# A change to a kernel

A Trainium2 kernel in Tile for eight cores. Each change is traced through the code before it is run; then its result is given, and at the end why.

## The inputs

From the reference program:

~~~python
kernel_name = 'mk_seq_postln_d1_jaxref_r4_cd425a'
~~~

The reference program's inputs, by name, type and shape, before any split over the cores:

~~~text
L0_attn_x: bfloat16 [8, 512, 256]
L0_attn_ln_w: bfloat16 [2, 256]
L0_attn_ln_b: bfloat16 [2, 256]
L0_attn_in_proj_w: bfloat16 [2, 1160, 256]
L0_attn_conv_w: bfloat16 [2, 640, 4]
L0_attn_conv_b: bfloat16 [2, 640]
L0_attn_dt_bias: bfloat16 [2, 8]
L0_attn_A_log: bfloat16 [2, 8]
L0_attn_D: bfloat16 [2, 8]
L0_attn_rms_w: bfloat16 [2, 512]
L0_attn_out_proj_w: bfloat16 [2, 256, 512]
L0_ffn_gate_w: bfloat16 [256, 8]
L0_ffn_gate_b: bfloat16 [8]
L0_ffn_w1: bfloat16 [8, 256, 2048]
L0_ffn_b1: bfloat16 [8, 2048]
L0_ffn_w2: bfloat16 [8, 1024, 256]
L0_ffn_b2: bfloat16 [8, 256]
~~~

## The kernel

This version passes the check below.

~~~python
import concourse.bass as bass
from concourse import mybir
from concourse import replica_groups as rg
F32 = mybir.dt.float32
F16 = mybir.dt.float16
BF16 = mybir.dt.bfloat16
ALU = mybir.AluOpType
ACT = mybir.ActivationFunctionType
EPS = 1e-5
CAP = 192
PRIO = 400
def input_shard_spec():
    return {"L0_attn_x": (("core_a", "core_b", "hbm"), None, None)}
def kernel(tc, ins, outs):
    nc = tc.nc
    V, S, G, T = nc.vector, nc.scalar, nc.gpsimd, nc.tensor
    out = outs[0]
    P = 128
    x_d = ins["L0_attn_x"]
    from contextlib import ExitStack
    with ExitStack() as es:
        cst = es.enter_context(tc.sbuf_pool(name="cst", bufs=1))
        sm = es.enter_context(tc.sbuf_pool(name="sm", bufs=2))
        aes = ExitStack()
        aw = aes.enter_context(tc.sbuf_pool(name="aw", bufs=1))
        wp = aes.enter_context(tc.sbuf_pool(name="wp", bufs=1))
        wk2 = aes.enter_context(tc.sbuf_pool(name="wk2", bufs=2))
        wk4 = aes.enter_context(tc.sbuf_pool(name="wk4", bufs=4))
        wk3 = aes.enter_context(tc.sbuf_pool(name="wk3", bufs=3))
        psM = aes.enter_context(tc.psum_pool(name="psM", bufs=2))
        psE = aes.enter_context(tc.psum_pool(name="psE", bufs=2))
        psS = aes.enter_context(tc.psum_pool(name="psS", bufs=1))
        xb = cst.tile([P, 4, 256], BF16, name="xb")
        nc.sync.dma_start(xb[:], x_d[0].rearrange("(c p) d -> p c d", p=P))
        wn, wdt, won = [], [], []
        rows = aw.tile([26, P], BF16, name="rows")
        cwr = aw.tile([10, 512], BF16, name="cwr")
        dtbr = aw.tile([1, 16], BF16, name="dtbr")
        AD = aw.tile([P, 2, 16], BF16, name="AD")
        def load_w(l):
            w_d = ins["L0_attn_in_proj_w"]
            wn.append(wp.tile([P, 9, 256], BF16, name=f"wn{l}"))
            wdt.append(wp.tile([8, 256], BF16, name=f"wdt{l}"))
            won.append(wp.tile([P, 2, 512], BF16, name=f"won{l}"))
            nc.sync.dma_start(wn[l][:, 4:9, :], w_d[l, 512:1152, :].rearrange("(j p) d -> p j d", p=P))
            nc.sync.dma_start(wdt[l][:], w_d[l, 1152:1160, :])
            nc.sync.dma_start(wn[l][:, 0:4, :], w_d[l, 0:512, :].rearrange("(j p) d -> p j d", p=P))
            nc.sync.dma_start(won[l][:], ins["L0_attn_out_proj_w"][l].rearrange("(j p) d -> p j d", p=P))
        nc.scalar.dma_start(rows[10:14, :], ins["L0_attn_ln_w"][:, :].rearrange("l (j p) -> (l j) p", p=P))
        nc.scalar.dma_start(rows[14:18, :], ins["L0_attn_ln_b"][:, :].rearrange("l (j p) -> (l j) p", p=P))
        nc.scalar.dma_start(rows[0:10, :], ins["L0_attn_conv_b"][:, :].rearrange("l (j p) -> (l j) p", p=P))
        nc.scalar.dma_start(rows[18:26, :], ins["L0_attn_rms_w"][:, :].rearrange("l (j p) -> (l j) p", p=P))
        nc.gpsimd.dma_start(cwr[:], ins["L0_attn_conv_w"][:, :, :].rearrange("l (j p) k -> (l j) (p k)", p=P))
        load_w(0)
        nc.gpsimd.dma_start(dtbr[:], ins["L0_attn_dt_bias"][:, :].rearrange("(o l) h -> o (l h)", o=1))
        nc.gpsimd.dma_start(AD[:, 0, :], ins["L0_attn_A_log"][:, :].flatten().partition_broadcast(P))
        nc.gpsimd.dma_start(AD[:, 1, :], ins["L0_attn_D"][:, :].flatten().partition_broadcast(P))
        load_w(1)
        gwb = cst.tile([P, 2, 8], BF16, name="gwb")
        nc.sync.dma_start(gwb[:], ins["L0_ffn_gate_w"][:, :].rearrange("(k p) e -> p k e", p=P))
        gbb = cst.tile([1, 8], BF16, name="gbb")
        nc.sync.dma_start(gbb[:], ins["L0_ffn_gate_b"][:].rearrange("(o e) -> o e", o=1))
        b1b = cst.tile([P, P], BF16, name="b1b")
        nc.sync.dma_start(b1b[:], ins["L0_ffn_b1"][:, :].rearrange("e (j p) -> (e j) p", p=P))
        b2b = cst.tile([8, 256], BF16, name="b2b")
        nc.sync.dma_start(b2b[:], ins["L0_ffn_b2"][:, :])
        w1s, w2s = [], []
        def load_expert(e, pool):
            w = pool.tile([P, 2, 2048], BF16, name=f"w1_{e}")
            nc.sync.dma_start(w[:], ins["L0_ffn_w1"][e].rearrange("(k p) f -> p k f", p=P))
            w1s.append(w)
            w = pool.tile([P, 8, 256], BF16, name=f"w2_{e}")
            nc.sync.dma_start(w[:], ins["L0_ffn_w2"][e].rearrange("(k p) f -> p k f", p=P))
            w2s.append(w)
        for e in range(6):
            load_expert(e, cst)
        nc.scalar.preload_act_table_set("natural_log_exp_and_others")
        wz = cst.tile([P, 256], F16, name="wz")
        V.memset(wz[:], 1.0)
        ones = cst.tile([P, P], F16, name="ones")
        V.memset(ones[:], 1.0)
        nhalf = cst.tile([P, 4], F32, name="nhalf")
        V.memset(nhalf[:], -0.5)
        epsT = cst.tile([P, 1], F32, name="epsT")
        V.memset(epsT[:], EPS)
        def sel(nm, op, pat, base, cm, dt=F16):
            t = cst.tile([P, P], dt, name=nm)
            G.affine_select(out=t[:], in_=ones[:], pattern=pat, compare_op=op, fill=0.0, base=base, channel_multiplier=cm)
            return t
        identb = sel("identb", ALU.is_equal, [[-1, P]], 0, 1, BF16)
        ident = sel("ident", ALU.is_equal, [[-1, P]], 0, 1)
        tri_inc = sel("tri_inc", ALU.is_ge, [[1, P]], 0, -1)
        tri_gt = sel("tri_gt", ALU.is_gt, [[-1, P]], 0, 1)
        tri_lt = sel("tri_lt", ALU.is_gt, [[1, P]], 0, -1)
        iotai = cst.tile([P, CAP], mybir.dt.int32, name="iotai")
        G.iota(iotai[:], pattern=[[1, CAP]], base=1, channel_multiplier=0)
        iota = cst.tile([P, CAP], F16, name="iota")
        G.tensor_copy(iota[:], iotai[:])
        gw = cst.tile([P, 2, 8], F16, name="gw")
        G.tensor_copy(gw[:], gwb[:])
        b1 = cst.tile([P, 8, 16], F32, name="b1")
        b2 = cst.tile([8, 256], F16, name="b2")
        G.tensor_copy(b2[:], b2b[:])
        vec = aw.tile([P, 26], F32, name="vec")
        cwf = aw.tile([P, 4, 10], F32, name="cwf")
        Aneg = aw.tile([P, 16], F32, name="Aneg")
        Dp = aw.tile([P, 2, 4], F32, name="Dp")
        BTs = []
        for i in range(2):
            t = aw.tile([P, 256], F16, name=f"BT{i}")
            V.memset(t[64:128, :], 0.0)
            BTs.append(t)
        pres = []
        for l in range(2):
            t = aw.tile([P, 5, 516], F16, name=f"pre{l}")
            V.memset(t[:, :, 0:4], 0.0)
            pres.append(t)
        WT = [aw.tile([P, 2, 1160], F16, name=f"WT{l}") for l in range(2)]
        WoT = [aw.tile([P, 4, 256], F16, name=f"WoT{l}") for l in range(2)]
        dconv = [aw.tile([P, 5, 4, P], F16, name=f"dconv{l}") for l in range(2)]
        dD = [aw.tile([P, 4, P], F16, name=f"dD{l}") for l in range(2)]
        def warm(ps, n, rhs=None):
            for _ in range(n):
                T.matmul(ps[:, 256:512], wz[:, 0:128], wz[:] if rhs is None else rhs, start=False, stop=True, skip_group_check=True)
        def prep_vec():
            ps = psM.tile([P, 26], BF16, name="mm", tag="mm")
            T.transpose(ps[:], rows[:], identb[0:26, 0:26])
            V.tensor_copy(vec[:], ps[:])
        def prep_cw():
            ps = psM.tile([P, 4, 10], BF16, name="mm", tag="mm")
            for k in range(4):
                T.transpose(ps[:, k, :], cwr[:].rearrange("r (p k) -> r k p", k=4)[:, k, :], identb[0:10, 0:10])
            V.tensor_copy(cwf[:], ps[:])
        def prep_b1():
            ps = psM.tile([P, P], BF16, name="mm", tag="mm")
            T.transpose(ps[:], b1b[:], identb[:])
            V.tensor_copy(b1[:].rearrange("p e j -> p (e j)"), ps[:])
        def prep_AD():
            S.activation(Aneg[:], AD[:, 0, :], ACT.Exp)
            G.tensor_scalar(Aneg[:], Aneg[:], -1.0, None, ALU.mult)
            for l in range(2):
                for hh in range(2):
                    G.tensor_copy(Dp[64 * hh:64 * hh + 64, l, :], AD[64 * hh:64 * hh + 64, 1, :].rearrange("p (l q two) -> p l q two", l=2, two=2)[:, l, :, hh])
        def prep_xbc(l):
            for k in range(2):
                ps = psM.tile([P, 5, P], BF16, name="mm", tag="mm")
                for j in range(5):
                    T.transpose(ps[:, j, :], wn[l][:, 4 + j, k * P:(k + 1) * P], identb[:])
                S.copy(WT[l][:, k, 512:1152], ps[:].rearrange("p a b -> p (a b)"))
            ps = psM.tile([P, 2, 8], BF16, name="mm", tag="mm")
            for k in range(2):
                T.transpose(ps[:, k, :], wdt[l][:, k * P:(k + 1) * P], identb[0:8, 0:8])
            S.copy(WT[l][:, :, 1152:1160], ps[:])
        def prep_z(l):
            for k in range(2):
                ps = psM.tile([P, 4, P], BF16, name="mm", tag="mm")
                for j in range(4):
                    T.transpose(ps[:, j, :], wn[l][:, j, k * P:(k + 1) * P], identb[:])
                S.copy(WT[l][:, k, 0:512], ps[:].rearrange("p a b -> p (a b)"))
        def prep_o(l):
            ps = psM.tile([P, 4, 256], BF16, name="mm", tag="mm")
            for j in range(4):
                for m in range(2):
                    T.transpose(ps[:, j, m * P:(m + 1) * P], won[l][:, m, j * P:(j + 1) * P], identb[:])
            for j in range(4):
                V.tensor_scalar(WoT[l][:, j, :], ps[:, j, :], vec[:, 18 + 4 * l + j:19 + 4 * l + j], None, ALU.mult)
        def prep_dconv(l, eng):
            for j in (4, 0, 1, 2, 3):
                for k in range(4):
                    eng.tensor_scalar(dconv[l][:, j, k, :], ident[:], cwf[:, k, 5 * l + j:5 * l + j + 1], None, ALU.mult)
        def prep_dD(l, eng):
            for j in range(4):
                eng.tensor_scalar(dD[l][:, j, :], ident[:], Dp[:, l, j:j + 1], None, ALU.mult)
        x1T = cst.tile([P, 2, 512], F16, name="x1T")
        hn = [cst.tile([P, 4, 256], F32, name=f"hn{l}") for l in range(2)]
        hx = cst.tile([P, 4, 256], F32, name="hx")
        hs = [xb, hn[0]]
        res = [xb, hx]
        x1h = cst.tile([P, 4, 256], F16, name="x1h")
        Ps0 = cst.tile([P, 4, 2 * CAP], F16, name="Ps0")
        xg0 = cst.tile([P, 2, 2 * CAP], F16, name="xg0")
        gmv = cst.tile([P, 4, 2], F32, name="gmv")
        grs = cst.tile([P, 4], F32, name="grs")
        lg = cst.tile([P, 4, 8], F32, name="lg")
        m8 = cst.tile([P, 4, 8], F32, name="m8")
        mk = cst.tile([P, 4, 8], F16, name="mk")
        posm = cst.tile([P, 4, 8], F32, name="posm")
        posB = cst.tile([P, 4, 8], F32, name="posB")
        st = {}
        def ln2(src, c0, dst, tag, pool):
            bs = sm.tile([P, 2, 6], F32, name="bs" + tag)
            mv = sm.tile([P, 2, 2], F32, name="mv" + tag)
            rs = sm.tile([P, 2], F32, name="rs" + tag)
            for c in range(2):
                V.bn_stats(bs[:, c, :], src[:, c0 + c, :])
                V.bn_aggr(mv[:, c, :], bs[:, c, :])
            if pool:
                V.tensor_scalar(rs[:], mv[:, :, 1], EPS, None, ALU.add)
                G.tensor_tensor(rs[:], rs[:], nhalf[:, 0:2], ALU.pow)
            else:
                S.activation(rs[:], mv[:, :, 1], ACT.Ln, bias=epsT[:])
                S.activation(rs[:], rs[:], ACT.Exp, scale=-0.5)
            for c in range(2):
                V.tensor_scalar(dst(c), src[:, c0 + c, :], mv[:, c, 0:1], rs[:, c:c + 1], ALU.subtract, ALU.mult)
        def A_steps(l, g):
            D = st[(l, g)] = {}
            hps, hpt = (psE, "pe") if (l, g) == (1, 1) else (psM, "mm")
            c0 = 2 * g
            def a0():
                u = D["u"] = wk2.tile([P, 2, 256], F16, name="u")
                ln2(hs[l], c0, lambda c: u[:, c, :], "a", (l, g) == (1, 1))
            def a1():
                uT = D["uT"] = wk2.tile([P, 2, 256], F16, name="uT")
                pst = hps.tile([P, 4, 2, P], F16, name=hpt, tag=hpt)
                ps = pst[:, 0:2]
                if l + g == 1:
                    for k in range(6):
                        T.transpose(pst[:, 3, 1, :], ident[:], ident[:])
                for k in range(2):
                    for c in range(2):
                        T.transpose(ps[:, k, c, :], D["u"][:, c, k * P:(k + 1) * P], ident[:])
                for k in range(2):
                    w, b = vec[:, 10 + 2 * l + k:11 + 2 * l + k], vec[:, 14 + 2 * l + k:15 + 2 * l + k]
                    if (k == 0 and (l, g) != (1, 0)) or (l, g) == (1, 1):
                        V.tensor_scalar(uT[:, k, :], ps[:, k].rearrange("p c t -> p (c t)"), w, b, ALU.mult, ALU.add)
                    else:
                        S.activation(uT[:, k, :], ps[:, k].rearrange("p c t -> p (c t)"), ACT.Identity, bias=b, scale=w)
            def a2():
                pst = psS.tile([P, 512], F32, name="sm", tag="sm")
                ps = pst[:, 0:16].rearrange("p (c h) -> p c h", c=2)
                for c in range(2):
                    T.matmul(ps[:, c, :], ones[0:1, :], dtbr[:, 8 * l:8 * l + 8], start=(c == 0), stop=False, skip_group_check=True)
                    for k in range(2):
                        T.matmul(ps[:, c, :], D["uT"][:, k, c * P:(c + 1) * P], WT[l][:, k, 1152:1160], start=False, stop=(k == 1), skip_group_check=True)
                D["pdt"] = ps
            def a2s():
                ps = D["pdt"]
                ab = sm.tile([P, 2, 8], F32, name="ab")
                S.activation(ab[:], ps, ACT.Abs)
                S.activation(ab[:], ab[:], ACT.Exp, scale=-1.0)
                S.activation(ab[:], ab[:], ACT.Ln, bias=1.0)
                dt = D["dt"] = wk2.tile([P, 2, 8], F32, name="dt")
                V.scalar_tensor_tensor(dt[:], ps, 0.0, ab[:], ALU.max, ALU.add)
                dA = sm.tile([P, 2, 8], F32, name="dA")
                V.tensor_tensor(dA[:], dt[:], Aneg[:, 8 * l:8 * l + 8].unsqueeze(1).broadcast_to([P, 2, 8]), ALU.mult)
                dAh = D["dAh"] = wk2.tile([P, 2, 8], F16, name="dAh")
                V.tensor_scalar(dAh[:], dA[:], -30000.0, None, ALU.max)
                Wt = D["Wt"] = [wk3.tile([P, 8, P], F16, name="Wt") for _ in range(2)]
                for c in range(2):
                    for eng, o in ((V, slice(0, 4)), (V if (l, g, c) == (1, 1, 0) else G, slice(4, 8))):
                        eng.tensor_tensor(Wt[c][:, o], tri_inc[:].unsqueeze(1).broadcast_to([P, 4, P]),
                                          dAh[:, c, o].unsqueeze(2).broadcast_to([P, 4, P]), ALU.mult)
            def a3(js):
                def f():
                    ps = hps.tile([P, 2, 256], F32, name=hpt, tag=hpt)
                    n = len(js)
                    for i, j in enumerate(js):
                        for k in range(2):
                            T.matmul(ps[:, i, :], WT[l][:, k, 512 + j * P:512 + (j + 1) * P], D["uT"][:, k, :], start=(i == 0 and k == 0), stop=(k == 1), skip_group_check=True)
                    (S.copy if js[0] == 0 or l == 1 else V.tensor_copy)(pres[l][:, js[0]:js[0] + n, 4 + 256 * g:260 + 256 * g], ps[:, 0:n, :])
                return f
            def a4():
                ps = psS.tile([P, 2, 8], F32, name="sm", tag="sm")
                T.matmul(ps[:].rearrange("p c h -> p (c h)"), tri_gt[:], D["dAh"][:].rearrange("p c h -> p (c h)"), start=True, stop=True)
                de = D["de"] = wk2.tile([P, 2, 8], F16, name="de")
                S.activation(de[:], ps[:], ACT.Exp)
                D["L"] = [wk4.tile([P, 8, P], F16, name="L") for _ in range(2)]
                D["E"] = wk2.tile([P, 2, 4, P], F16, name="E")
                D["El"] = wk2.tile([P, 2, 4, 1], F32, name="El")
            def a5(c, q):
                def f():
                    ps = psE.tile([P, 4, P], F32, name="pe", tag="pe")
                    T.matmul(ps[:], tri_gt[:], D["Wt"][c][:, 4 * q:4 * q + 4, :], start=True, stop=True)
                    S.activation(D["L"][c][:, 4 * q:4 * q + 4, :], ps[:], ACT.Exp)
                return f
            def a5e(c):
                def f():
                    ps = psE.tile([P, 4, P], F32, name="pe", tag="pe")
                    for hh in range(2):
                        T.matmul(ps[64 * hh:64 * hh + 64], ones[:, 0:64], D["Wt"][c][:].rearrange("p (q two) t -> p q two t", two=2)[:, :, hh, :], start=True, stop=True, skip_group_check=True)
                    S.activation(D["E"][:, c], ps[:], ACT.Exp)
                    S.activation(D["El"][:, c], ps[:, :, P - 1:P], ACT.Exp)
                return f
            def a6(js):
                def f():
                    if js[0] == 4:
                        D["xT"] = wk2.tile([P, 4, 256], F16, name="xT")
                        D["CC"] = wk2.tile([P, 256], F16, name="CC")
                        D["BT"] = BTs[g]
                    ps = psE.tile([P, 2, 256], F32, name="pe", tag="pe") if js[0] == 2 and (l == 0 or g == 1) else psM.tile([P, 2, 256], F32, name="mm", tag="mm")
                    for i, j in enumerate(js):
                        for k in range(4):
                            T.matmul(ps[:, i, :], dconv[l][:, j, k, :], pres[l][:, j, 256 * g + 1 + k:256 * g + 257 + k], start=(i == 0 and k == 0), stop=(k == 3), skip_group_check=True)
                    for i, j in enumerate(js):
                        cb = vec[:, 5 * l + j:5 * l + j + 1]
                        if j < 4:
                            S.activation(D["xT"][:, j, :], ps[:, i, :], ACT.Silu, bias=cb)
                        else:
                            S.activation(D["BT"][0:64, :], ps[0:64, i, :], ACT.Silu, bias=cb[0:64])
                            S.activation(D["CC"][64:128, :], ps[64:128, i, :], ACT.Silu, bias=cb[64:128])
                            (G if (l, g) == (1, 0) else V).tensor_copy(D["CC"][0:64, :], D["CC"][64:128, :])
                return f
            def a7(jp):
                def f():
                    if jp == 0:
                        D["zs"] = wk2.tile([P, 4, 256], F16, name="zs")
                    ps = psM.tile([P, 2, 256], F32, name="mm", tag="mm")
                    for i in range(2):
                        j = 2 * jp + i
                        for k in range(2):
                            T.matmul(ps[:, i, :], WT[l][:, k, j * P:(j + 1) * P], D["uT"][:, k, :], start=(i == 0 and k == 0), stop=(k == 1), skip_group_check=True)
                    S.activation(D["zs"][:, 2 * jp:2 * jp + 2, :], ps[:], ACT.Silu)
                return f
            def hp(f):
                def g():
                    with tc.high_priority(offset=PRIO):
                        f()
                return g
            H = dict(ln=hp(a0), uT=hp(a1), dt=hp(a2), sp=hp(a2s), p4=a3((4,)), p01=a3((0, 1)), p23=a3((2, 3)), de=a4)
            C = dict(L=[a5(0, 0), a5(0, 1), a5(1, 0), a5(1, 1)], E=[a5e(0), a5e(1)], bc=a6((4,)), x=[a6((0, 1)), a6((2, 3))], z=[a7(0), a7(1)])
            return H, C
        def B_pre(l, g):
            D = st[(l, g)]
            def p0():
                px = psS.tile([P, 2, 4, P], F16, name="px", tag="px")
                for cc in range(2):
                    for j in range(4):
                        T.transpose(px[:, cc, j, :], D["xT"][:, j, cc * P:cc * P + P], ident[:])
                pb = psS.tile([P, 2, P], F16, name="pbt", tag="py" if (l, g) == (1, 0) else "sm")
                for cc in range(2):
                    T.transpose(pb[:, cc, :], D["BT"][:, cc * P:cc * P + P], ident[:])
                xdt = D["xdt"] = wk2.tile([P, 2, 8, 64], F16, name="xdt")
                Bt = D["Bt"] = wk2.tile([P, 2, 64], F16, name="Bt")
                (V.tensor_copy if (l, g) == (1, 0) else S.copy)(Bt[:], pb[:, :, 0:64])
                D["xdd"] = []
                for cc in range(2):
                    V.tensor_tensor(xdt[:, cc], px[:, cc].rearrange("p a (b q) -> p (a b) q", q=64),
                                    D["dt"][:, cc, :].unsqueeze(2).broadcast_to([P, 8, 64]), ALU.mult)
                    if 2 * g + cc < 3:
                        xdd = wk2.tile([P, 8, 64], F16, name="xdd")
                        G.tensor_tensor(xdd[:], xdt[:, cc], D["de"][:, cc, :].unsqueeze(2).broadcast_to([P, 8, 64]), ALU.mult)
                        D["xdd"].append(xdd)
            def p1():
                pg = psE.tile([P, 2, P], F32, name="pe", tag="pe") if (l, g) == (1, 1) else psS.tile([P, 2, P], F32, name="pg", tag="pb")
                for cc in range(2):
                    T.matmul(pg[:, cc, :], D["BT"][:, cc * P:cc * P + P], D["CC"][:, cc * P:cc * P + P], start=(cc == 0), stop=True, skip_group_check=True)
                Gm = wk2.tile([P, 2, P], F16, name="Gm")
                V.tensor_tensor(Gm[:], pg[:], tri_inc[:].unsqueeze(1).broadcast_to([P, 2, P]), ALU.mult)
                D["M"] = []
                for cc in range(2):
                    M = wk2.tile([P, 8, P], F16, name="M")
                    V.tensor_tensor(M[:], D["L"][cc][:], Gm[:, cc, :].unsqueeze(1).broadcast_to([P, 8, P]), ALU.mult)
                    D["M"].append(M)
                    if 2 * g + cc > 0:
                        (V if (l, g) == (1, 1) else G).tensor_tensor(D["E"][:, cc], D["E"][:, cc], D["CC"][:, cc * P:cc * P + P].unsqueeze(1).broadcast_to([P, 4, P]), ALU.mult)
            return [p0, p1]
        def B_steps(l, g, cc):
            D = st[(l, g)]
            c = 2 * g + cc
            cs = slice(cc * P, cc * P + P)
            R = {}
            def b2():
                py = R["py"] = (psE.tile([P, 4, P], F32, name="pe", tag="pe") if (g, cc) == (1, 1) else psS.tile([P, 4, P], F32, name="py", tag="py"))
                for q in range(4):
                    T.matmul(py[:, q, :], dD[l][:, q, :], D["xT"][:, q, cs], start=(q == 0), stop=False, skip_group_check=True)
                if c > 0:
                    S0 = st[(l, "S")]
                    for h in range(8):
                        o = slice((h % 2) * 64, (h % 2) * 64 + 64)
                        T.matmul(py[o, h // 2, :], S0[o, h // 2, :], D["E"][o, cc, h // 2, :], start=False, stop=False, skip_group_check=True)
            def b3():
                py = R["py"]
                for h in range(8):
                    o = (h % 2) * 64
                    T.matmul(py[o:o + 64, h // 2, :], D["xdt"][:, cc, h, :], D["M"][cc][:, h, :], start=False, stop=True, skip_group_check=True)
                if cc == 0:
                    D["yz"] = wk2.tile([P, 4, 256], F16, name="yz")
                def state():
                    if c < 3:
                        pS = psS.tile([P, 4, 64], F32, name="pb", tag="pb")
                        for hh in range(2):
                            T.matmul(pS[64 * hh:64 * hh + 64], D["Bt"][:, cc, :], D["xdd"][cc][:].rearrange("p (q two) x -> p q two x", two=2)[:, :, hh, :], start=True, stop=True, skip_group_check=True)
                        Sn = wk2.tile([P, 4, 64], F16, name="Sn")
                        if c == 0:
                            V.tensor_copy(Sn[:], pS[:])
                        else:
                            tmp = wk2.tile([P, 4, 64], F32, name="tmp")
                            (G if (l, g) == (1, 1) else V).tensor_tensor(tmp[:], st[(l, "S")][:], D["El"][:, cc].broadcast_to([P, 4, 64]), ALU.mult)
                            V.tensor_tensor(Sn[:], pS[:], tmp[:], ALU.add)
                        st[(l, "S")] = Sn
                def prod():
                    V.tensor_tensor(D["yz"][:, :, cs], py[:], D["zs"][:, :, cs], ALU.mult)
                    sq = R["sq"] = wk2.tile([P, 4, P], BF16, name="sq")
                    if (l, g) == (1, 1):
                        S.activation(sq[:], D["yz"][:, :, cs], ACT.Square)
                    else:
                        V.tensor_tensor(sq[:], D["yz"][:, :, cs], D["yz"][:, :, cs], ALU.mult)
                for f in ((prod, state) if (l, g) == (1, 1) else (state, prod)):
                    f()
            def b4():
                pqt = psS.tile([P, 512], F32, name="sm", tag="sm")
                pq = pqt[:, 0:1]
                if (l, g) == (1, 1):
                    warm(pqt, 2)
                for j in range(4):
                    T.matmul(pq, R["sq"][:, j, :], ones[:, 0:1], start=(j == 0), stop=(j == 3), skip_group_check=True)
                rr = sm.tile([P, 1], F32, name="rr")
                V.tensor_scalar(rr[:], pq, 1.0 / 512.0, EPS, ALU.mult, ALU.add)
                G.tensor_tensor(rr[:], rr[:], nhalf[:, 0:1], ALU.pow)
                R["rr"] = rr
            def b5():
                rr = R["rr"]
                po = psS.tile([P, 256], F32, name="pb", tag="pb")
                for j in range(4):
                    T.matmul(po[:], D["yz"][:, j, cs], WoT[l][:, j, :], start=(j == 0), stop=(j == 3))
                V.scalar_tensor_tensor(hn[l][:, c, :], po[:], rr[:], res[l][:, c, :], ALU.mult, ALU.add)
                if l == 0:
                    G.tensor_tensor(hx[:, c, :], hn[0][:, c, :], xb[:, c, :], ALU.add)
            def b45():
                b4()
                b5()
            return [b2, b3, b45, b4, b5]
        def G_steps(c):
            ya = hn[1][:, c, :]
            def ga():
                bs = sm.tile([P, 6], F32, name="gbs")
                V.bn_stats(bs[:], ya)
                V.bn_aggr(gmv[:, c, :], bs[:])
                S.activation(grs[:, c:c + 1], gmv[:, c, 1:2], ACT.Ln, bias=epsT[:])
                S.activation(grs[:, c:c + 1], grs[:, c:c + 1], ACT.Exp, scale=-0.5)
            def gb():
                V.tensor_scalar(x1h[:, c, :], ya, gmv[:, c, 0:1], grs[:, c:c + 1], ALU.subtract, ALU.mult)
            def g1():
                ps = psE.tile([P, 8, P], F16, name="pe", tag="pe")
                for k in range(3 if c < 2 else 8):
                    T.transpose(ps[:, 7, :], ident[:], ident[:])
                for k in range(2):
                    T.transpose(ps[:, k, :], x1h[:, c, k * P:(k + 1) * P], ident[:])
                S.copy(x1T[:, :, c * P:(c + 1) * P], ps[:, 0:2, :])
                pgt = psM.tile([P, 512], F32, name="mm", tag="mm")
                pg = pgt[:, 0:8]
                T.matmul(pg, ones[0:1, :], gbb[:], start=True, stop=False, skip_group_check=True)
                warm(pgt, 2 if c < 2 else 3)
                for k in range(2):
                    T.matmul(pg, x1T[:, k, c * P:(c + 1) * P], gw[:, k, :], start=False, stop=(k == 1), skip_group_check=True)
                st[("pg", c)] = pg
            def g2():
                pg = st[("pg", c)]
                V.max(m8[:, c, :], pg)
                V.tensor_scalar(mk[:, c, :], pg, m8[:, c, 1:2], None, ALU.is_ge)
                if c < 2:
                    V.tensor_copy(lg[:, c, :], pg)
            def g3():
                ppt = psS.tile([P, 512], F32, name="px", tag="px")
                pp = ppt[:, 0:8]
                if c < 2:
                    warm(ppt, 2)
                for i in range(c):
                    T.matmul(pp, ones[:], mk[:, i, :], start=(i == 0), stop=False, skip_group_check=True)
                T.matmul(pp, tri_lt[:], mk[:, c, :], start=(c == 0), stop=True, skip_group_check=True)
                V.scalar_tensor_tensor(posm[:, c, :], pp, 1.0, mk[:, c, :], ALU.add, ALU.mult)
            def g4():
                if c < 2:
                    g3()
                for i in range(2):
                    V.tensor_scalar(Ps0[:, c, i * CAP:(i + 1) * CAP], iota[:], posm[:, c, i:i + 1], None, ALU.is_equal)
                if c == 0:
                    st["gat"] = [psS.tile([P, 512], F32, name="py", tag="py"), psS.tile([P, 512], F32, name="pb", tag="pb")]
                for k in range(2):
                    T.matmul(st["gat"][k][:, 0:2 * CAP], x1h[:, c, k * P:(k + 1) * P], Ps0[:, c, :], start=(c == 0), stop=(c == 3), skip_group_check=True)
                if c == 3:
                    fin = psE.tile([P, 512], F32, name="pe", tag="pe")
                    for n, rhs in ((8, mk[:, 3, :].unsqueeze(1).broadcast_to([P, 16, 8])), (5, Ps0[:, 3, 0:P])):
                        for _ in range(n):
                            T.matmul(fin[:, 0:P], wz[:, 0:P], rhs, start=True, stop=True, skip_group_check=True)
                if c == 3:
                    silu_set()
                    V.tensor_copy(xg0[:, 0, :], st["gat"][0][:, 0:2 * CAP])
                    S.copy(xg0[:, 1, :], st["gat"][1][:, 0:2 * CAP])
                if c > 1:
                    V.tensor_copy(lg[:, c, :], st[("pg", c)])
                if c == 3:
                    V.tensor_copy(posB[:], posm[:])
            return dict(a=ga, b=gb, t=g1, m=g2, s=g3, p=g4)
        def merge(a, b):
            i = 0
            for n, f in enumerate(a):
                f()
                while i < len(b) and (i + 1) * len(a) <= (n + 1) * len(b):
                    b[i]()
                    i += 1
            for f in b[i:]:
                f()
        def exp_set():
            nc.scalar.preload_act_table_set("natural_log_exp_and_others")
        def silu_set():
            nc.scalar.preload_act_table_set("silu_and_others")
        def run(*fs):
            for f in fs:
                f()
        order = tc.manual_schedule(engines={mybir.EngineType.Activation})
        with order:
            (H0, C0), (H1, C1) = A_steps(0, 0), A_steps(0, 1)
            wps = psS.tile([P, 512], F32, name="py", tag="py")
            T.matmul(wps[:], ones[:], wz[:, 0:1].broadcast_to([P, 512]), start=True, stop=True, skip_group_check=True)
            warm(wps, 18)
            H0["ln"]()
            warm(wps, 6, st[(0, 0)]["u"][:, 0, :])
            prep_vec()
            prep_cw()
            H1["ln"]()
            H0["uT"]()
            warm(wps, 6, st[(0, 0)]["uT"][:, 0, :])
            prep_AD()
            prep_xbc(0)
            run(H0["dt"], H0["sp"], H0["p4"], H0["p01"], H0["p23"], H0["de"])
            prep_dconv(0, V)
            prep_dD(0, V)
            run(H1["uT"], *C0["L"][:2], H1["dt"], H1["sp"], *C0["L"][2:], *C0["E"], H1["p4"], H1["p01"], H1["p23"], H1["de"])
            prep_z(0)
            prep_o(0)
            run(*C1["L"], *C1["E"], silu_set, C0["bc"], *C0["x"], *C0["z"])
            Bp, B0, B1 = B_pre(0, 0), B_steps(0, 0, 0), B_steps(0, 0, 1)
            run(Bp[1], Bp[0], C1["bc"], B0[0], C1["x"][0], B0[1], C1["x"][1], B0[2], *C1["z"], exp_set)
            prep_xbc(1)
            run(*B1[:3])
            prep_dconv(1, V)
            prep_dD(1, V)
            (H2, C2), (H3, C3) = A_steps(1, 0), A_steps(1, 1)
            Bp, B0, B1 = B_pre(0, 1), B_steps(0, 1, 0), B_steps(0, 1, 1)
            run(H2["ln"], Bp[0], Bp[1], H2["uT"], B0[0], H2["dt"], H2["sp"], B0[1], H2["p4"], H2["p01"], H2["p23"], H2["de"], B0[2], *B1[:3])
            prep_z(1)
            prep_o(1)
            run(*C2["L"], *C2["E"], silu_set)
            Bp, B0, B1 = B_pre(1, 0), B_steps(1, 0, 0), B_steps(1, 0, 1)
            with tc.manual_schedule(engines={mybir.EngineType.PE, mybir.EngineType.DVE}):
                run(H3["ln"], C2["bc"], C2["x"][0], H3["uT"], C2["x"][1], C2["z"][0], H3["dt"], Bp[1], C2["z"][1])
                run(Bp[0], exp_set, H3["sp"], B0[0], H3["p4"], H3["p01"], H3["p23"], H3["de"], B0[1])
            run(*C3["L"], *C3["E"], silu_set, C3["bc"], B0[2], *B1[:2], *C3["x"])
            prep_b1()
            Bp3, B2, B3 = B_pre(1, 1), B_steps(1, 1, 0), B_steps(1, 1, 1)
            Gs = [G_steps(c) for c in range(4)]
            run(Bp3[0], B1[2], *C3["z"], exp_set)
            run(Bp3[1], Gs[0]["a"])
            G0, G1, G2, G3 = Gs
            with tc.manual_schedule(engines={mybir.EngineType.DVE}):
                run(B2[0], B2[1], G1["a"], G0["b"], B3[0], G1["b"], G0["t"], B3[1], G0["m"], B2[3], G1["t"], B2[4], B3[3], G2["a"], G1["m"], B3[4],
                    G3["a"], G2["b"], G0["p"], G3["b"], G2["t"], G3["t"], G1["p"], G2["m"], G3["m"], G2["s"], G2["p"], G3["s"], G3["p"])
        aes.close()
        wk = es.enter_context(tc.sbuf_pool(name="moe", bufs=1))
        wk2 = es.enter_context(tc.sbuf_pool(name="moe2", bufs=2))
        wk3 = es.enter_context(tc.sbuf_pool(name="moe3", bufs=4))
        psH = es.enter_context(tc.psum_pool(name="psH", bufs=4))
        psG = es.enter_context(tc.psum_pool(name="psG", bufs=2))
        psO = es.enter_context(tc.psum_pool(name="psO", bufs=1))
        for e in (6, 7):
            load_expert(e, wk)
        Ps = [Ps0] + [wk.tile([P, 4, 2 * CAP], F16, name=f"Ps{p}") for p in range(1, 4)]
        Pw = [wk.tile([P, 4, 2 * CAP], F16, name=f"Pw{p}") for p in range(4)]
        def slots(p):
            for c in range(4):
                for i in range(2):
                    e = 2 * p + i
                    V.tensor_scalar(Ps[p][:, c, i * CAP:(i + 1) * CAP], iota[:], posB[:, c, e:e + 1], None, ALU.is_equal)
        def wslots(p):
            for c in range(4):
                for i in range(2):
                    e = 2 * p + i
                    G.tensor_scalar(Pw[p][:, c, i * CAP:(i + 1) * CAP], iota[:], posB[:, c, e:e + 1], Wg[:, c, e:e + 1], ALU.is_equal, ALU.mult)
        acct = [psO.tile([P, 2, 256], F32, name=f"acc{g}") for g in range(2)]
        acc = [acct[c // 2][:, c % 2, :] for c in range(4)]
        xgs, pts, ats, yws = {}, {}, {}, {}
        def gather(p):
            xg = wk2.tile([P, 2, 2 * CAP], F16, name="xg")
            for k in range(2):
                ps = psG.tile([P, 2 * CAP], F32, name="gt", tag="gt")
                for c in range(4):
                    T.matmul(ps[:], x1h[:, c, k * P:(k + 1) * P], Ps[p][:, c, :], start=(c == 0), stop=(c == 3))
                (V.tensor_copy if k == 0 else S.copy)(xg[:, k, :], ps[:])
            xgs[p] = xg
        def ptrans(p):
            pt = wk2.tile([P, 3, 4, P], F16, name="pt")
            for hf in range(2):
                ps = psG.tile([P, 6, P], F16, name="gt", tag="gt")
                for i in range(6):
                    b, c = divmod(hf * 6 + i, 4)
                    T.transpose(ps[:, i, :], Pw[p][:, c, b * P:(b + 1) * P], ident[:])
                (V.tensor_copy if hf == 0 else S.copy)(pt[:].rearrange("p b c t -> p (b c) t")[:, hf * 6:hf * 6 + 6, :], ps[:])
            pts[p] = pt
        def w1(p, i, fs):
            e = 2 * p + i
            if p not in ats:
                ats[p] = wk2.tile([P, 8, 2 * CAP], BF16, name="at")
            o = slice(i * CAP, (i + 1) * CAP)
            for f in fs:
                ps = psH.tile([P, 2, CAP], F32, name="h", tag="h")
                for g in range(2):
                    col = (1 - g) * 1024 + f * P
                    for k in range(2):
                        T.matmul(ps[:, g, :], w1s[e][:, k, col:col + P], xgs[p][:, k, o], start=(g == 0 and k == 0), stop=(k == 1), skip_group_check=True)
                sg = wk3.tile([P, CAP], BF16, name="sg")
                S.activation(sg[:], ps[:, 0, :], ACT.Silu, bias=b1[:, e, 8 + f:9 + f])
                V.scalar_tensor_tensor(ats[p][:, f, o], ps[:, 1, :], b1[:, e, f:f + 1], sg[:], ALU.add, ALU.mult)
        def w2(p, last=False):
            yw = wk2.tile([P, 3, 256], BF16, name="yw")
            at = ats[p]
            for b in range(3):
                ps = psH.tile([P, 256], F32, name="y", tag="h")
                if b == 1:
                    for i in range(2):
                        for f in range(8):
                            T.matmul(ps[64 * i:64 * i + 64, :], at[:, f, P + 64 * i:P + 64 * i + 64], w2s[2 * p + i][:, f, :],
                                     start=(f == 0), stop=(f == 7), skip_group_check=True)
                else:
                    for f in range(8):
                        T.matmul(ps[:], at[:, f, b * P:(b + 1) * P], w2s[2 * p + b // 2][:, f, :], start=(f == 0), stop=(f == 7))
                (V.tensor_copy if b == 1 else S.copy)(yw[:, b, :], ps[:])
            yws[p] = yw
        def scatter(p):
            order = [(b, c) for b in range(3) for c in range(4)]
            if p == 3:
                order = [(0, 0), (0, 1), (1, 0), (1, 1), (0, 2), (2, 0), (2, 1), (0, 3), (1, 2), (1, 3), (2, 2), (2, 3)]
            for b, c in order:
                T.matmul(acc[c], pts[p][:, b, c, :], yws[p][:, b, :], start=False, stop=(p == 3 and b == 2), skip_group_check=True)
        with tc.manual_schedule(engines={mybir.EngineType.PE, mybir.EngineType.Activation, mybir.EngineType.Pool}):
            xgs[0] = xg0
            for c in range(4):
                T.matmul(acc[c], ident[:], x1h[:, c, :], start=(c % 2 == 0), stop=False, skip_group_check=True)
            mid = sm.tile([P, 4, 1], F32, name="mid")
            V.tensor_tensor(mid[:], m8[:, :, 0:1], m8[:, :, 1:2], ALU.add)
            ex = sm.tile([P, 4, 8], F32, name="ex")
            V.scalar_tensor_tensor(ex[:], mid[:].broadcast_to([P, 4, 8]), -0.5, lg[:], ALU.mult, ALU.add)
            S.activation(ex[:], ex[:], ACT.Tanh)
            V.tensor_scalar(ex[:], ex[:], 0.5, 0.5, ALU.mult, ALU.add)
            Wg = sm.tile([P, 4, 8], F32, name="Wg")
            V.tensor_tensor(Wg[:], ex[:], mk[:], ALU.mult)
            Wgh = sm.tile([P, 4, 8], F16, name="Wgh")
            V.tensor_copy(Wgh[:], Wg[:])
            ppt = psG.tile([P, 512], F32, name="pp", tag="gt")
            pp = ppt[:, 0:8]
            for c in range(4):
                T.matmul(pp, ones[:], mk[:, c, :], start=(c == 0), stop=(c == 3), skip_group_check=True)
            mxf = sm.tile([P, 1], F32, name="mxf")
            V.tensor_reduce(mxf[:], pp, mybir.AxisListType.X, ALU.max)
            mxi = sm.tile([P, 1], mybir.dt.int32, name="mxi")
            V.tensor_copy(mxi[:], mxf[:])
            wslots(0)
            slots(1)
            pwt = psG.tile([8, 4, P], F16, name="pwt", tag="gt")
            w1(0, 0, range(0, 2))
            for c in range(4):
                T.transpose(pwt[:, c, :], Wgh[:, c, :], ident[:])
            WgT = sm.tile([8, 4, P], F16, name="WgT")
            S.copy(WgT[:], pwt[:])
            w1(0, 0, range(2, 4))
            for c in range(4):
                T.matmul(acc[c], WgT[:, c, :], b2[:], start=False, stop=False, skip_group_check=True)
            for p in range(4):
                w1(p, 0, range(4, 8))
                if p == 0:
                    over = nc.values_load(mxi[0:1, 0:1], min_val=0, max_val=512)
                w1(p, 1, range(0, 4))
                if p < 3:
                    gather(p + 1)
                w1(p, 1, range(4, 8))
                ptrans(p)
                if p < 3:
                    if p < 2:
                        slots(p + 2)
                    wslots(p + 1)
                if p == 3:
                    nc.scalar.preload_act_table_set("natural_log_exp_and_others")
                w2(p)
                if p < 3:
                    w1(p + 1, 0, range(0, 4))
                scatter(p)
            with tc.If(over > CAP):
                Wov = wk.tile([P, 4, 8], F32, name="Wov")
                V.tensor_scalar(Wov[:], posm[:], float(CAP), None, ALU.is_gt)
                V.tensor_tensor(Wov[:], Wov[:], Wg[:], ALU.mult)
                for e in range(8):
                    for c in range(4):
                        at = wk.tile([P, 8, P], BF16, name="ato")
                        for f in range(8):
                            ps = psH.tile([P, 2, P], F32, name="h", tag="h")
                            for g in range(2):
                                col = (1 - g) * 1024 + f * P
                                for k in range(2):
                                    T.matmul(ps[:, g, :], w1s[e][:, k, col:col + P], x1T[:, k, c * P:(c + 1) * P], start=(g == 0 and k == 0), stop=(k == 1), skip_group_check=True)
                            sg = wk3.tile([P, P], BF16, name="sg")
                            S.activation(sg[:], ps[:, 0, :], ACT.Silu, bias=b1[:, e, 8 + f:9 + f])
                            V.scalar_tensor_tensor(at[:, f, :], ps[:, 1, :], b1[:, e, f:f + 1], sg[:], ALU.add, ALU.mult)
                        ps = psH.tile([P, 256], F32, name="y", tag="h")
                        for f in range(8):
                            T.matmul(ps[:], at[:, f, :], w2s[e][:, f, :], start=(f == 0), stop=(f == 7))
                        yo = wk.tile([P, 256], F32, name="yo")
                        V.tensor_scalar(yo[:], ps[:], Wov[:, c, e:e + 1], None, ALU.mult)
                        V.tensor_tensor(acc[c], acc[c], yo[:], ALU.add)
                nc.scalar.preload_act_table_set("natural_log_exp_and_others")
        obs = [wk.tile([P, 256], BF16, name=f"ob{c}") for c in range(4)]
        every = [wk.tile([P, 8, 256], BF16, name=f"every{c}") for c in range(4)]
        bs, mv, rs = ([wk.tile([P, n], F32, name=f"o{t}{c}") for c in range(4)] for n, t in ((6, "bs"), (2, "mv"), (1, "rs")))
        with tc.manual_schedule(engines={mybir.EngineType.DVE, mybir.EngineType.Activation}):
            for g in range(2):
                for c in (2 * g, 2 * g + 1):
                    V.bn_stats(bs[c][:], acc[c])
                    V.bn_aggr(mv[c][:], bs[c][:])
                    S.activation(rs[c][:], mv[c][:, 1:2], ACT.Ln, bias=epsT[:])
                    S.activation(rs[c][:], rs[c][:], ACT.Exp, scale=-0.5)
                for c in (2 * g, 2 * g + 1):
                    V.tensor_scalar(obs[c][:], acc[c], mv[c][:, 0:1], rs[c][:], ALU.subtract, ALU.mult)
        o_d = out[:, :, :].rearrange("r (c p) d -> p r c d", p=P)
        with tc.collective(replica_groups=[list(range(8))], shared_outs=[t[:] for t in every], sems=4) as cc:
            for arm in tc.SwitchCoreId([mybir.EngineType.Pool, mybir.EngineType.SP, mybir.EngineType.Activation], n=128):
                rank = arm.logical % 8
                base = arm.logical - rank
                root = rg.PhysicalAddress.from_phys(rg.logical_to_physical_core_id(base))
                for c in range(4):
                    cc.remote_dma(every[c][:, rank, :], obs[c][:], remote_sem=cc.sems[c],
                                  pid=root.pnc, routing_id=root.rid, dma_engine_mask=rg.get_dma_mask_from_physical(arm.pa.phys, root.phys))
                if rank == 0:
                    total = sum(rg.get_dma_mask_from_physical(rg.logical_to_physical_core_id(base + r), root.phys).bit_count() for r in range(8))
                    for c in range(4):
                        cc.wait_inc(cc.sems[c], total, acquire=[every[c][:]])
                        (nc.sync if c % 2 == 0 else nc.scalar).dma_start(out=o_d[:, :, c, :], in_=every[c][:])
~~~

## The check

Each version is built for the chip and then run in the instruction-level simulator with its race detector on. The run must end, and the outputs must be finite and agree with the reference within bounds. A version can fail by a data race, a semaphore race, a deadlock, NaN or inf, wrong values, a read of memory that it has not written, or a refusal by the build. The simulator fills memory that was never written with NaN and refuses most reads of bytes that still belong to an earlier tile. Tile gives a tile its slot at its first write; tiles of one tag take their slots in the order in which the code first writes them, while other ready work may be reordered; a deadlock over slots is found when the kernel is built.

## Change 1, to the kernel above

~~~diff
--- before.py
+++ after.py
@@ -213,7 +213,7 @@
                 uT = D["uT"] = wk2.tile([P, 2, 256], F16, name="uT")
                 pst = hps.tile([P, 4, 2, P], F16, name=hpt, tag=hpt)
                 ps = pst[:, 0:2]
-                if l + g == 1:
+                if (l, g) == (0, 1):
                     for k in range(6):
                         T.transpose(pst[:, 3, 1, :], ident[:], ident[:])
                 for k in range(2):
@@ -326,7 +326,7 @@
                 for cc in range(2):
                     for j in range(4):
                         T.transpose(px[:, cc, j, :], D["xT"][:, j, cc * P:cc * P + P], ident[:])
-                pb = psS.tile([P, 2, P], F16, name="pbt", tag="py" if (l, g) == (1, 0) else "sm")
+                pb = psM.tile([P, 2, P], F16, name="mm", tag="mm") if (l, g) == (0, 1) else psS.tile([P, 2, P], F16, name="pbt", tag="py" if (l, g) == (1, 0) else "sm")
                 for cc in range(2):
                     T.transpose(pb[:, cc, :], D["BT"][:, cc * P:cc * P + P], ident[:])
                 xdt = D["xdt"] = wk2.tile([P, 2, 8, 64], F16, name="xdt")
@@ -341,7 +341,7 @@
                         G.tensor_tensor(xdd[:], xdt[:, cc], D["de"][:, cc, :].unsqueeze(2).broadcast_to([P, 8, 64]), ALU.mult)
                         D["xdd"].append(xdd)
             def p1():
-                pg = psE.tile([P, 2, P], F32, name="pe", tag="pe") if (l, g) == (1, 1) else psS.tile([P, 2, P], F32, name="pg", tag="pb")
+                pg = psE.tile([P, 2, P], F32, name="pe", tag="pe") if g == 1 else psS.tile([P, 2, P], F32, name="pg", tag="pb")
                 for cc in range(2):
                     T.matmul(pg[:, cc, :], D["BT"][:, cc * P:cc * P + P], D["CC"][:, cc * P:cc * P + P], start=(cc == 0), stop=True, skip_group_check=True)
                 Gm = wk2.tile([P, 2, P], F16, name="Gm")
@@ -352,7 +352,7 @@
                     V.tensor_tensor(M[:], D["L"][cc][:], Gm[:, cc, :].unsqueeze(1).broadcast_to([P, 8, P]), ALU.mult)
                     D["M"].append(M)
                     if 2 * g + cc > 0:
-                        (V if (l, g) == (1, 1) else G).tensor_tensor(D["E"][:, cc], D["E"][:, cc], D["CC"][:, cc * P:cc * P + P].unsqueeze(1).broadcast_to([P, 4, P]), ALU.mult)
+                        (V if g == 1 else G).tensor_tensor(D["E"][:, cc], D["E"][:, cc], D["CC"][:, cc * P:cc * P + P].unsqueeze(1).broadcast_to([P, 4, P]), ALU.mult)
             return [p0, p1]
         def B_steps(l, g, cc):
             D = st[(l, g)]
@@ -405,8 +405,12 @@
                 for j in range(4):
                     T.matmul(pq, R["sq"][:, j, :], ones[:, 0:1], start=(j == 0), stop=(j == 3), skip_group_check=True)
                 rr = sm.tile([P, 1], F32, name="rr")
-                V.tensor_scalar(rr[:], pq, 1.0 / 512.0, EPS, ALU.mult, ALU.add)
-                G.tensor_tensor(rr[:], rr[:], nhalf[:, 0:1], ALU.pow)
+                if c > 0:
+                    S.activation(rr[:], pq, ACT.Ln, scale=1.0 / 512.0, bias=epsT[:])
+                    S.activation(rr[:], rr[:], ACT.Exp, scale=-0.5)
+                else:
+                    V.tensor_scalar(rr[:], pq, 1.0 / 512.0, EPS, ALU.mult, ALU.add)
+                    G.tensor_tensor(rr[:], rr[:], nhalf[:, 0:1], ALU.pow)
                 R["rr"] = rr
             def b5():
                 rr = R["rr"]
@@ -522,16 +526,19 @@
             run(*C1["L"], *C1["E"], silu_set, C0["bc"], *C0["x"], *C0["z"])
             Bp, B0, B1 = B_pre(0, 0), B_steps(0, 0, 0), B_steps(0, 0, 1)
             run(Bp[1], Bp[0], C1["bc"], B0[0], C1["x"][0], B0[1], C1["x"][1], B0[2], *C1["z"], exp_set)
+            run(*B1[:3])
             prep_xbc(1)
-            run(*B1[:3])
             prep_dconv(1, V)
             prep_dD(1, V)
             (H2, C2), (H3, C3) = A_steps(1, 0), A_steps(1, 1)
             Bp, B0, B1 = B_pre(0, 1), B_steps(0, 1, 0), B_steps(0, 1, 1)
-            run(H2["ln"], Bp[0], Bp[1], H2["uT"], B0[0], H2["dt"], H2["sp"], B0[1], H2["p4"], H2["p01"], H2["p23"], H2["de"], B0[2], *B1[:3])
+            run(Bp[1], Bp[0], H2["ln"], H2["uT"], B0[0], H2["dt"], H2["sp"], B0[1], H2["p4"], H2["p01"], H2["p23"], H2["de"], B0[2], *B1[:2])
+            fil = psM.tile([P, 512], F32, name="mm", tag="mm")
+            for t in (st[(0, 1)]["xdt"][:, 1, 0:4, :], st[(0, 1)]["M"][0][:, 0:2, :]):
+                warm(fil, 4, t)
             prep_z(1)
             prep_o(1)
-            run(*C2["L"], *C2["E"], silu_set)
+            run(*C2["L"][:3], B1[2], C2["L"][3], *C2["E"], silu_set)
             Bp, B0, B1 = B_pre(1, 0), B_steps(1, 0, 0), B_steps(1, 0, 1)
             with tc.manual_schedule(engines={mybir.EngineType.PE, mybir.EngineType.DVE}):
                 run(H3["ln"], C2["bc"], C2["x"][0], H3["uT"], C2["x"][1], C2["z"][0], H3["dt"], Bp[1], C2["z"][1])
~~~

### Trace

1. The hunks, in order.
 - a1: the six filler transposes into `pst[:, 3, 1, :]` now run only for (0,1), no longer for (1,0). PSUM tag `mm`.
 - p0: for (0,1), `pb` moves from psS tag `sm` to psM tag `mm`, [P,2,P] F16.
 - p1: `pg` of (0,1) moves from psS tag `pb` to psE tag `pe`.
 - p1: the in-place product on `D["E"]` of (0,1) moves from Pool to DVE.
 - b4: for c > 0, `rr` is made by an ACT Ln and Exp in place of DVE plus a Pool pow.
 - Schedule: `B1[:3]` of (0,0) precedes `prep_xbc(1)`. `Bp[1], Bp[0]` of (0,1) precede `H2["ln"]`. `B1[2]` of (0,1) moves behind three `C2["L"]` steps.
 - New `fil`, psM tag `mm`, one bank, written by eight `warm` matmuls in columns 256:512.

2. Filler in a1. For (1,0) the tile `pst` keeps its real transposes into `pst[:, 0:2]`, and only `ps[:, k]` is read. Nothing read `[:, 3, 1, :]`, so the removal loses no producer.

3. PSUM room. psM holds 2 banks, psE 2, and psS the four tags sm, py, px and pb: 8 in all. The moved tiles are 512 B and 1024 B per partition, each under one 2 KiB bank, and no tag is added. `pb` of (0,1) is written by two transposes, then read by `S.copy(Bt[:], pb[:, :, 0:64])` within the same step. `pg` is read by the `Gm` product directly after its two matmuls. No `mm` or `pe` tile is held open across them.

4. Does `Bp[1]` before `Bp[0]` read anything that p0 makes? p1 reads `BT`, `CC`, `L` and `E`, all written by C1 earlier, and `tri_inc`. It makes `Gm` and `M`. p0 makes `xdt`, `Bt` and `xdd`, whose first readers are `B0[1]` and `B1[1]`. The swap closes there. (0,0) already runs in that order.

5. DVE product on E: inputs `D["E"][:, cc]` and `D["CC"]`, both SBUF F16 starting at partition 0, so both are in one quadrant. The in-place operand matches element for element. It is legal.

6. b4 on ACT: input `pq` is PSUM [P,1], bias `epsT` is SBUF [P,1] F32, and the output is SBUF. The value is exp(-0.5·ln(sum/512 + EPS)), which equals pow(sum/512 + EPS, -0.5). `epsT` is memset at the start. Which table set is active? For (0,0,1) and (0,1,*) it is the exp/ln set. For (1,0,1), `B1[2]` runs after `silu_set` and before `exp_set`. The Trainium skill's ScalarE page says that the compiler back end puts a table load before every activation that needs one, so this costs time and not values.

7. ACT is in program order under `order`. Could the new ACT pair close a cycle? For (1,1), Ln waits on four matmuls, which wait on `sq`, an ACT Square from the earlier `B2[1]` or `B3[1]`. All of these producers precede Ln in program order. `rr` has 2 slots, and each is read by its b5 before two further ones are made. No cycle results.

8. The moved `B1[2]` of (0,1). It reads `yz`, `sq` 1 and `WoT[0]`, and writes `hn[0][:, 3]` and `hx[:, 3]`. The first later reader of `hn[0]` chunk 3 is `H3["ln"]`, in the next block. `yz` of (1,0) takes the slot of (0,0). `sq` of (1,0,0) comes after. Tag `sm`: pdt, de and the pqt of `B0[2]` are consumed earlier, and H3 dt comes later. Tag `pb`: po, with no state tile at c = 3. All are sound.

9. `prep_xbc(1)` later: `WT[1]` is first read by `H2["dt"]`, still after it. `H2["ln"]` reads `hn[0]` chunks 0 and 1, written by b5 of (0,0). That holds.

10. `M` with 2 slots: M0 and M1 of (0,1) replace those of (0,0), whose last reads are in b3 of (0,0), earlier. `fil` reads M0 of (0,1) before `Bp[1]` of (1,0) first writes its M0. `xdt` of (1,0) takes the slot of (0,0). No slot is awaited by a reader that comes later.

11. `fil` shapes. `xdt[:, 1, 0:4, :]` is 4·64 = 256 columns and `M[0][:, 0:2, :]` is 2·128 = 256. The output `ps[:, 256:512]` is 256. Both are F16, written by p0 and p1, and the stationary `wz[:, 0:128]` is F16. A 2-D output with a 3-D moving operand is also the form of the `fin` matmuls on `mk`. Legal.

12. What do the `warm` matmuls find in the bank? Each has `start=False`, and `fil` gets no `start=True` matmul at all. The `mm` tiles first written before `fil` are, in order: pb, H2's pst, p4, p01, p23. With two slots `fil` takes the bank of p01 (or, at worst, p23). p01 runs i = 0, k = 0 with `start=True`, which clears the bits. Its matmuls then write columns 0:256 (i = 0) and 256:512 (i = 1), leaving the bits set on all 512. The ACT copy that drains it does not touch the bits.

13. The Trainium skill's PSUM page says a matmul without `first_mm` adds where the bit is set. So the first `warm(fil, ...)` adds onto columns 256:512 of p01's old result: an accumulate reads those bytes, and they belong to the earlier tile. `fil` has written none of them.

14. Is this the same as other `warm` calls? `wps` is opened by a 512-column `start=True` matmul. `pgt` has `start=True` before its `warm`. In b4, `warm(pqt, 2)` comes first, but `sm` tiles write only columns 0:16, 0:1 or 0:128, and each later `start=True` clears the bank, so 256:512 is clear and is overwritten. In g3 the bank `px` last held F16 transposes, which set no bits by that page; after c = 0 the `start=True` of `pp` clears again. None of those accumulates onto another tile's set columns, so they do not close `fil`.

15. Does it reach the output? `fil` is never read, the old data are finite, and the sums would not change any result. The harm is only the accumulate read itself, if the simulator counts that as a read of an earlier tile's bytes. It follows the written-bits and refuses such reads, which points to a refusal; whether its check covers the accumulate side of a matmul is not visible in the lines.

16. Weighing: slots, values and orders elsewhere close. The one access without a closing line is the first `warm(fil, 4, t)`, an accumulate into p01's leftover columns on every schedule. The forecast is a stale PSUM read at that matmul, with a real chance that the check ignores it and the version passes.

Verdict before the run: it reads memory that it has not written, or goes out of bounds (chance of passing: 45 in 100).

### Result

The version read memory that it had not written, or went out of bounds.

~~~text
concourse.bass_interp.WorkerFailure: Worker process crashed during simulation: 1 (exit code 1), 2 (exit code 1), 3 (exit code 1), 4 (exit code 1), 5 (exit code 1), 6 (exit code 1), 7 (exit code 1), 8 (exit code 1)
Worker 1 raised RuntimeError: Attempt to read data for psum tensor mm_962 (id: 72) accessed memory that's potentially conflicting with
- mm_903 (line 255, id: 66)
(The other workers' errors are in this exception's `raised`, and on stderr.)
~~~

## Trying a fix

Steps 12 and 13 found this. Tensor mm_962 (id 72) is `fil`, and mm_903 (id 66), whose number line 255 is, is a3's `ps = hps.tile(...)`, by the slot count p01. The first `warm(fil, 4, t)` needs an opening `start=True` matmul.

~~~diff
--- before.py
+++ after.py
@@ -535,6 +535,7 @@
             run(Bp[1], Bp[0], H2["ln"], H2["uT"], B0[0], H2["dt"], H2["sp"], B0[1], H2["p4"], H2["p01"], H2["p23"], H2["de"], B0[2], *B1[:2])
             fil = psM.tile([P, 512], F32, name="mm", tag="mm")
-            for t in (st[(0, 1)]["xdt"][:, 1, 0:4, :], st[(0, 1)]["M"][0][:, 0:2, :]):
-                warm(fil, 4, t)
+            T.matmul(fil[:, 256:512], wz[:, 0:128], st[(0, 1)]["xdt"][:, 1, 0:4, :], start=True, stop=True, skip_group_check=True)
+            for n, t in ((3, st[(0, 1)]["xdt"][:, 1, 0:4, :]), (4, st[(0, 1)]["M"][0][:, 0:2, :])):
+                warm(fil, n, t)
             prep_z(1)
             prep_o(1)
~~~

The opening matmul clears the bank's bits and overwrites exactly columns 256:512, so the seven `warm` matmuls behind it add only onto what `fil` wrote. The count stays eight, with the same operands and the same PSUM slot. The other `warm` calls keep their predecessors. What remains is a fault later in the run that this one hid, such as in the moved `B1[2]` or the Ln and Exp under the silu set; the trace closes most of that. Chance of passing: 88 in 100.

The patched version passed the check.

The run confirms that an opened `fil` passes; it was not run on a chip. The patch cures the accumulate onto old bytes and adds no order: the opening matmul takes the place of one of the eight fillers, waits for the same `xdt`, and nothing of the change is given up. Line 255 alone does not show whether the earlier tile was p01 or p23; "by the slot count p01" rests on the trace's count.

## Why change 1 failed

The Trainium skill's PSUM page gives the rule: a matmul without `first_mm` adds where the written-bit is set. The passing kernel's `warm` calls meet a bank opened by `start=True`, or clear bits in those columns. On a chip only unused sums would differ: nothing reads `fil`, and the bank's next users clear its bits. Only the checker objects (not run on a chip).

The trace in hindsight. The deciding steps are 12 and 13.

Step 14 has one false statement: "`sm` tiles write only columns 0:16, 0:1 or 0:128". In b4 of (1,1), `warm(pqt, 2)` itself writes columns 256:512 of an `sm` tile. The step's conclusion survives, because the `start=(j == 0)` matmul that follows clears the bank's bits before the next b4.

Step 4 names only readers outside p0: the `xdd` product inside p0 reads `xdt` first, which leaves the swap sound.

Step 15 left open whether the check covers the accumulate side of a matmul; the message settles that it does. For step 12's "p01 (or, at worst, p23)", line 255 alone does not decide: it is the tile of `a3`, which makes both.

To carry over. When matmuls with `start=False`, fillers included, are put on a fresh PSUM tile, check that a `start=True` matmul on the same bank and 32-partition quadrants opens that tile first, that the tile itself has already written those columns (with zeros, say), or that the bits are clear in every column written.
